# A change to a kernel

A Trainium2 kernel in raw Bass. Each change is traced through the code before it is run; then its result is given, and at the end why.

## The inputs

From the reference program:

~~~python
kernel_name = 'mk_adj_ffn_d1_adj_r2_51ba83'
~~~

The reference program's inputs, by name, type and shape:

~~~text
x: float32 [10000, 128]
adj: float32 [10000, 10000]
L0_gnn_item_feat: float32 [10000, 128]
L0_gnn_W_item: float32 [128, 128]
L0_gnn_b_item: float32 [128]
L0_gnn_W_user: float32 [128, 128]
L0_gnn_b_user: float32 [128]
L0_ffn_gate_w: float32 [128, 8]
L0_ffn_gate_b: float32 [8]
L0_ffn_W1: float32 [8, 128, 256]
L0_ffn_b1: float32 [8, 256]
L0_ffn_W2: float32 [8, 256, 128]
L0_ffn_b2: float32 [8, 128]
~~~

## The kernel

This version passes the check below. Parts that the changes do not touch are left out, as marked.

~~~python
import concourse.bass as bass
from concourse import mybir
from contextlib import ExitStack
import numpy as np
P = 128
N = 10000
D = 128
E = 8
H = 256
HH = H // P
T = 500
NB = N // T
Q = 4
TQ = P
TW = Q * TQ
SQ = 32
KT = N // P
KREM = N - KT * P
CT = 2
NC = KT // CT
NPOS = NC + 1
RAW = 8
SPL = 4
GT = 3
GD = GT * D
NG = KT // GT
NPAIR = NG // 2
ISLOTS = 5
HBANKS = 4
EPS = 1e-5
LO_ROW = 32
GS = 9
LO_REST = 2 * LO_ROW
REST = LO_REST + KREM
assert NC * CT == KT and NG * GT == KT and NPAIR * 2 == NG
assert NPOS % RAW == 0 and NPOS % SPL == 0
def groups_by(p):
    return min(NG + 1, 2 * p // GT + HBANKS) if p >= 0 else 0
def groups_at(p):
    return range(groups_by(p - 1), groups_by(p))
HLAG = 3
def groups_split_at(p):
    return groups_at(0) if p == 0 else groups_at(p - HLAG) if p > HLAG else ()
T_TURN, T_GATE = 0, 15
U_DENSE = 37
STARTS = (13, 20, 23, 28, 34, 39, 42, 48)
DOWNS = (20, 24, 35, 40, 42, 45, 51, 58)
SCALES = (35, 36, 38, 42, 48, 52, 59, 60)
ADDS = (36, 37, 41, 46, 50, 56, 60, 61)
SPREADS = 4
S_SPREAD = (36, 36, 36, 36, 43, 44, 46, 50)
W_SPLIT = 14
WEIGHTS_FROM = 3
A_RELU, A_MOMENTS, A_NORM, A_EXP, A_SEND, A_STORE, A_USER, A_FFN, A_SCALED = 1, 5, 13, 22, 28, 30, 17, 4, 5
V_X1, V_STATS, V_NORM, V_XN, V_LO, V_USTATS, V_UTURN, V_UNORM, V_SCALED = 1, 2, 3, 11, 13, 8, 11, 31, 5
S_ROWS = 7
A_UHIGH, V_ULOW = 33, 34
S_TAIL, S_USER = 13, 25
V_LOGITS, V_PROB, V_COMPARE, V_RANK, V_WEIGHT = 20, 22, 23, 24, 25
P1_TURN, P1_SUSER = 1, 29
P1_GATE, P1_STARTS, P1_DOWNS = 17, (17, 21, 24, 28, 34, 39, 42, 48), (22, 26, 35, 40, 42, 45, 51, 58)
P1_NORM, P1_USER = 15, 21
P1_XN, P1_LO, P1_USTATS, P1_UTURN, P1_LOGITS = 14, 16, 17, 19, 21
def since(engine, semaphore, count):
    if not isinstance(count, int) or count > 0:
        engine.wait_ge(semaphore, count)
def build(nc, adj_main, adj_rem, xT, xR, itemT, item_rem, w_itemT, b_item, w_userT, b_user, gate_w,
          gate_b_rows, w1, b1, w2, b2, ident, before, outT):
    fp32 = mybir.dt.float32
    fp32r = mybir.dt.float32r
    ALU = mybir.AluOpType
    ACT = mybir.ActivationFunctionType
    AX = mybir.AxisListType
    with ExitStack() as ctx:
        def sb(name, shape, dt=fp32):
            return ctx.enter_context(nc.sbuf_tensor(name, shape, dt))
        def bank(name):
            return ctx.enter_context(nc.psum_tensor(name, [P, 512], fp32))
        def sem(name):
            return ctx.enter_context(nc.semaphore(name))
        h_hi = sb("h_hi", [P, (KT + 1) * D], fp32r)
        h_lo = sb("h_lo", [P, KT * D], fp32r)
        with ExitStack() as whole:
            raw = [whole.enter_context(nc.sbuf_tensor(f"raw{s}", [P, CT * T], fp32)) for s in range(RAW)]
# ... lines 85 to 102 left out
        with ExitStack() as whole:
            r_sb = whole.enter_context(nc.sbuf_tensor("r_sb", [P, T], fp32))
            xr_sb = whole.enter_context(nc.sbuf_tensor("xr_sb", [P, Q * D], fp32))
        u_lo = sb("u_lo", [P, T], fp32r)
        u_hi = sb("u_hi", [P, Q * D], fp32r)
        x1_sb = sb("x1_sb", [P, TW])
        o_sb = sb("o_sb", [P, T])
        xn_sb = sb("xn_sb", [P, TW])
        xn_hi = sb("xn_hi", [P, T], fp32r)
        xn_lo = sb("xn_lo", [P, T], fp32r)
        xt_sb = sb("xt_sb", [P, Q * D])
        stats_sb = [sb(f"stats_sb{n}", [TQ, Q * 6]) for n in range(2)]
        moments_sb = [sb(f"moments_sb{n}", [P, SQ]) for n in range(2)]
        turned_sb = [sb(f"turned_sb{n}", [P, SQ]) for n in range(2)]
        mean_sb = [m[:, 0:Q] for m in moments_sb]
        rstd_sb = [m[:, 2 * Q:3 * Q] for m in moments_sb]
# ... lines 119 to 125 left out
        prob_sb = sb("prob_sb", [TQ, Q * E])
        rank_sb = sb("rank_sb", [TQ, Q * E])
        cw_sb = sb("cw_sb", [TQ, Q * E])
        cwT_sb = sb("cwT_sb", [P, SQ])
        with ExitStack() as whole:
            g_sb = [whole.enter_context(nc.sbuf_tensor(f"g_sb{s}", [P, HH * T], fp32)) for s in range(2)]
        g_lo = [sb(f"g_lo{s}", [P, HH * T], fp32r) for s in range(2)]
        with ExitStack() as first_pass:
            items = [first_pass.enter_context(nc.sbuf_tensor(f"items{s}", [P, 2 * GD], fp32)) for s in range(ISLOTS)]
            w_item_sb = first_pass.enter_context(nc.sbuf_tensor("w_item_sb", [P, D], fp32))
            ones_sb = first_pass.enter_context(nc.sbuf_tensor("ones_sb", [P, P], fp32r))
            bias_rows = first_pass.enter_context(nc.sbuf_tensor("bias_rows", [P, GD], fp32r))
        g_hi = [sb(f"g_hi{s}", [P, HH * T], fp32r) for s in range(2)]
        spread_sb = [sb(f"spread_sb{s}", [P, T]) for s in range(SPREADS)]
        t_sb = [sb(f"t_sb{s}", [P, T]) for s in range(2)]
        scales = nc.dram_tensor("scales", (E * Q, TQ), fp32).ap()
        t_moments_rows = nc.dram_tensor("t_moments_rows", (SQ, TQ), fp32).ap()
        u_moments_rows = nc.dram_tensor("u_moments_rows", (SQ, TQ), fp32).ap()
        last_scales = nc.dram_tensor("last_scales", (E * Q, TQ), fp32).ap()
# ... lines 145 to 149 left out
        ps_g = bank("ps_g")
        ps_z = [bank(f"ps_z{j}") for j in range(HH)]
        ps_y = [bank(f"ps_y{s}") for s in range(2)]
        last_y = [ps_y[0], ps_y[1], acc, ps_x]
        ps_h = [ps_v, ps_g, ps_y[0], ps_z[0]]
        w_item_landed = sem("w_item_landed")
        b_item_landed = sem("b_item_landed")
        const_landed = sem("const_landed")
        item_landed = [sem(f"item_landed{s}") for s in range(ISLOTS)]
        bias_hi_ready = sem("bias_hi_ready")
        rest_ready = sem("rest_ready")
        bias_ready = sem("bias_ready")
        h_product = sem("h_product")
        h_hi_ready = sem("h_hi_ready")
        h_ready = sem("h_ready")
        w_hi_ready = sem("w_hi_ready")
        w_ready = sem("w_ready")
        w2_landed = [sem(f"w2_landed{n}") for n in range(-(-E * HH * D // T))]
        power_ready = sem("power_ready")
        raw_landed = [sem(f"raw_landed{s}") for s in range(RAW)]
        hi_ready = sem("hi_ready")
        lo_ready = sem("lo_ready")
        adj_used = sem("adj_used")
# ... lines 173 to 217 left out
        stored = sem("stored")
        block = ctx.enter_context(nc.Block())
        def val(ap):
            return ap.bitcast(fp32)
        def quarters(ap, width):
            return ap.rearrange("p (q c) -> p q c", c=width)
        b_item_raw = xn_sb
        landing = [g_sb[0][:, 0:T], g_sb[0][:, T:2 * T], t_sb[1], x1_sb, o_sb]
        def columns(rows, n):
            return rows[n * Q:(n + 1) * Q, :].rearrange("q t -> (q t)")[0:T].partition_broadcast(P)
        def expert(i, e):
            return i * E + (e - E)
        last_g, last_lo, last_hi = raw[0:SPL], a_lo[0:SPL], a_hi
        def is_last(i):
            return isinstance(i, int) and i == NB
        def at(i, usual, second):
            return second if isinstance(i, int) and i == 1 else usual
        def sum_bank(i):
            return ps_y[1] if isinstance(i, int) and i == 0 else acc
        def scales_at(i):
            return last_scales if is_last(i) else scales
        def scales_of(i, e):
            return scales_at(i).rearrange("(e q) t -> e (q t)", q=Q)[e, 0:T].partition_broadcast(P)
        def y_banks(i):
            return last_y if is_last(i) else ps_y
        def g_places(i):
            return (last_g, last_hi, last_lo) if is_last(i) else (g_sb, g_hi, g_lo)
        def pieces(width):
            return [(landing[n], at, min(T, width - at)) for n, at in enumerate(range(0, width, T))]
        w1_pieces = pieces(E * H)
        w2_pieces = pieces(E * HH * D)
# ... lines 249 to 252 left out
        consts = [(ident_sb, ident), (w_user_sb, w_userT), (b_user_sb, b_user), (gate_w_sb, gate_w),
                  (gate_b_sb, gate_b_rows), (b1_sb, b1), (b2_sb, b2),
                  (before_sb, before)]
        N_CONST = 16 * (len(consts) + len(w1_pieces))
        @block.sync
        def _(sp):
            def load_items(c):
                if c >= ISLOTS:
                    sp.wait_ge(h_product, 2 * (c - ISLOTS) + 2)
                if c < NPAIR:
                    sp.dma_start(items[c % ISLOTS][:, :], itemT[c]).then_inc(item_landed[c % ISLOTS], 16)
                else:
                    sp.dma_start(items[c % ISLOTS][:, 0:P], item_rem).then_inc(item_landed[c % ISLOTS], 16)
            def load_step(i, p):
                s = p % RAW
                since(sp, adj_used, i * NPOS + (p - RAW + 1))
                if p < NC:
                    sp.dma_start(raw[s][:, :], adj_main[i, p]).then_inc(raw_landed[s], 16)
                else:
                    sp.dma_start(raw[s][0:REST, 0:T], adj_rem[i]).then_inc(raw_landed[s], 16)
            def load_xr(i):
                sp.dma_start(xr_sb[0:TQ, :], xR[i]).then_inc(xr_landed, 16)
            def load_x(i):
                sp.dma_start(x_sb[:, :], xT[i]).then_inc(x_landed, 16)
            def spread_tail(i, p):
                if p == S_TAIL:
                    sp.wait_ge(t_stored, i * 16)
                    sp.dma_start(xt_sb[:, 0:T], columns(t_moments_rows, 0)).then_inc(t_spread, 16)
                    sp.dma_start(r_sb[:, :], columns(t_moments_rows, 2)).then_inc(t_spread, 16)
            def spread_moments(i, p):
                if p == at(i, S_USER, P1_SUSER):
                    sp.wait_ge(u_stored, i * 16 + 16)
                    since(sp, xn_ready, i)
                    sp.dma_start(xr_sb[:, 0:T], columns(u_moments_rows, 0)).then_inc(u_spread, 16)
                    sp.dma_start(r_sb[:, :], columns(u_moments_rows, 2)).then_inc(u_spread, 16)
# ... lines 288 to 297 left out
            def spread(i, p):
                for e in range(E):
                    if p != S_SPREAD[e]:
                        continue
                    if e == 0:
                        sp.wait_ge(cw_stored, i * 16)
                    since(sp, scaled, expert(i, e) - (SPREADS - 1))
                    sp.dma_start(spread_sb[e % SPREADS][:, :],
                                 scales_of(i, e)).then_inc(spread_landed[e % SPREADS], 16)
# ... lines 307 to 323 left out
            for p in range(NPOS):
                spread(NB - 1, p + NPOS)
                spread_tail(NB, p)
                spread(NB, p)
            for p in range(NPOS, 2 * NPOS):
                spread(NB, p)
        @block.gpsimd
        def _(pool):
            nc.gpsimd.memset(power_sb[:, :], -0.5).then_inc(power_ready, 1)
            pool.wait_ge(adj_used, WEIGHTS_FROM)
            for dst, src in consts:
                pool.dma_start(dst[:, :], src).then_inc(const_landed, 16)
            for landed, at, width in w1_pieces:
                pool.dma_start(landed[:, 0:width], w1[:, at:at + width]).then_inc(const_landed, 16)
            pool.wait_ge(power_ready, 1)
            def user(i):
                pool.wait_ge(u_var, i + 1)
                nc.gpsimd.tensor_tensor(rstd_sb[0], var_sb[0][:, :], power_sb[:, :], ALU.pow).then_inc(u_rstd, 1)
            def tail(i):
                pool.wait_ge(t_var, i)
                nc.gpsimd.tensor_tensor(rstd_sb[1], var_sb[1][:, :], power_sb[:, :], ALU.pow).then_inc(t_rstd, 1)
            user(0)
            for n, (landed, at, width) in enumerate(w2_pieces):
                pool.wait_ge(w_ready, n + 2)
                pool.dma_start(landed[:, 0:width], w2[:, at:at + width]).then_inc(w2_landed[n], 16)
            with pool.Fori(1, NB) as i:
                tail(i)
                user(i)
            tail(NB)
        @block.scalar
        def _(act):
            act.dma_start(w_item_sb[:, :], w_itemT).then_inc(w_item_landed, 16)
            act.dma_start(b_item_raw[0:1, 0:D], b_item).then_inc(b_item_landed, 16)
            def h_hi_part(b, at, rows, cols, product):
                act.wait_ge(h_product, product)
                nc.scalar.activation(h_hi[0:rows, at], ps_h[b][0:rows, 0:cols], ACT.Copy).then_inc(h_hi_ready, 1)
            def h_hi_group(g):
                if g < NG:
                    h_hi_part(g % HBANKS, slice(g * GD, (g + 1) * GD), P, GD, g + 1)
                else:
                    act.wait_ge(bias_hi_ready, 1)
                    h_hi_part(g % HBANKS, slice(KT * D, (KT + 1) * D), REST, D, g + 1)
            def split_hi(i, p):
                s, q = p % RAW, p % SPL
                act.wait_ge(raw_landed[s], i * (16 * (NPOS // RAW)) + 16 * (p // RAW + 1))
                if not (isinstance(i, int) and i == 0 and p < SPL):
                    act.wait_ge(adj_used, i * NPOS + (p - SPL + 1))
                rows, cols = (P, CT * T) if p < NC else (REST, T)
                nc.scalar.activation(a_hi[q][0:rows, 0:cols], raw[s][0:rows, 0:cols],
                                     ACT.Copy).then_inc(hi_ready, 1)
            def weights(p):
                n, odd = divmod(p - W_SPLIT, 2)
                if p >= W_SPLIT and odd == 0 and n < len(weight_parts):
                    hi, _, landed = weight_parts[n]
                    if n <= len(w1_pieces):
                        act.wait_ge(const_landed, N_CONST)
                    else:
                        act.wait_ge(w2_landed[n - len(w1_pieces) - 1], 16)
                    nc.scalar.activation(hi, landed, ACT.Copy).then_inc(w_hi_ready, 1)
            def user(i, p):
                if p == A_UHIGH:
                    act.wait_ge(u_normed, i + 1)
                    nc.scalar.activation(u_hi[:, 0:T], xn_sb[:, 0:T], ACT.Copy).then_inc(u_hi_ready, 1)
                if p == at(i, A_USER, P1_USER):
                    act.wait_ge(u_turned, i + 1)
                    since(act, u_spread, i * 32)
                    act.dma_start(u_moments_rows.rearrange("r (b j) -> b r j", j=SQ), turned_sb[0][:, :]).then_inc(u_stored, 16)
            def tail(i, p):
                if p == A_RELU:
                    act.wait_ge(adj_used, i * NPOS)
                    nc.scalar.activation(r_sb[:, :], sum_bank(i - 1)[:, 0:T], ACT.Relu, bias=b_user_sb[:, 0:1]).then_inc(relu_ready, 1)
                if p == at(i, A_NORM, P1_NORM):
                    act.wait_ge(xn_ready, i)
                    since(act, z_done, (i - 1) * (E * HH))
                    nc.scalar.activation(xn_hi[:, :], xn_sb[:, 0:T], ACT.Copy).then_inc(xn_hi_ready, 1)
                if p == A_MOMENTS:
                    act.wait_ge(t_squared, i)
                    since(act, t_spread, i * 32 - 32)
                    act.dma_start(t_moments_rows.rearrange("r (b j) -> b r j", j=SQ), turned_sb[1][:, :]).then_inc(t_stored, 16)
                if p == A_EXP:
                    act.wait_ge(shift_ready, i)
                    nc.scalar.activation(exp_sb[:, :], shift_sb[:, :], ACT.Exp).then_inc(exp_ready, 1)
                if p == A_SEND:
                    act.wait_ge(cwT_ready, i)
                    if not is_last(i):
                        since(act, scaled, expert(i, 0))
                    act.dma_start(scales_at(i).rearrange("r (b j) -> b r j", j=SQ), cwT_sb[:, :]).then_inc(cw_stored, 16)
            def gelu(i, e):
                g, _, _ = g_places(i)
                since(act, down_done, expert(i, e) - (len(g) - 1))
                for j in range(HH):
                    act.wait_ge(z_done, i * (E * HH) + (HH * (e - E) + j + 1))
                    nc.scalar.activation(g[e % len(g)][:, j * T:(j + 1) * T], ps_z[j][:, 0:T], ACT.Gelu,
                                         bias=b1_sb[:, e * HH + j:e * HH + j + 1]).then_inc(gelu_ready, 1)
            def high(i, e):
                g, hi, _ = g_places(i)
                act.wait_ge(gelu_ready, i * (E * HH) + (HH * (e - E) + HH))
                nc.scalar.activation(hi[e % len(g)][:, :], g[e % len(g)][:, :], ACT.Copy).then_inc(g_hi_ready, 1)
            def experts(i, p):
                starts = at(i, STARTS, P1_STARTS)
                if p - A_FFN in starts:
                    gelu(i, starts.index(p - A_FFN))
                if p - A_SCALED in starts:
                    high(i, starts.index(p - A_SCALED))
            def finish(i):
                act.wait_ge(added, expert(i, 0))
                act.dma_start(outT[i - 2], o_sb[:, :]).then_inc(stored, 16)
            def one_pass(i, with_tail, with_finish):
                for p in range(NPOS):
                    split_hi(i, p)
                    if not with_tail:
                        for g in groups_split_at(p):
                            h_hi_group(g)
                        weights(p)
                    if with_tail:
                        tail(i, p)
                    if with_finish:
                        experts(i - 1, p + NPOS)
                        if p == A_STORE:
                            finish(i)
# ... lines 444 to 446 left out
            one_pass(0, False, False)
            act.wait_ge(w_ready, len(weight_parts))
            one_pass(1, True, False)
            with act.Fori(2, NB) as i:
# ... lines 451 to 478 left out
            gelu(NB, 7)
            high(NB, 7)
            finish(NB + 1)
            act.wait_ge(stored, 16 * NB)
        @block.vector
        def _(dve):
            nc.vector.memset(val(h_hi[:, KT * D:]), 0.0)
            nc.vector.memset(x1_sb[:, T:], 0.0)
            nc.vector.memset(moments_sb[0][:, :], 0.0)
            nc.vector.memset(moments_sb[1][:, :], 0.0)
            nc.vector.memset(xn_sb[:, T:], 0.0)
            nc.vector.memset(val(bias_rows[:, :]), 0.0)
            nc.vector.memset(val(ones_sb[:, :]), 0.0).then_inc(bias_hi_ready, 1)
            dve.wait_ge(bias_hi_ready, 1)
            nc.vector.memset(val(ones_sb[0:1, :]), 1.0)
            nc.vector.memset(val(ones_sb[LO_ROW:LO_ROW + 1, :]), 1.0)
            dve.wait_ge(b_item_landed, 16)
            bias = b_item_raw[0:1, 0:D].unsqueeze(1).to_broadcast([1, GT, D])
            row_hi = quarters(bias_rows[0:1, 0:GD], D)
            nc.vector.tensor_copy(row_hi, bias).then_inc(bias_hi_ready, 1)
            dve.wait_ge(bias_hi_ready, 2)
            nc.vector.tensor_tensor(quarters(bias_rows[LO_ROW:LO_ROW + 1, 0:GD], D), bias, val(row_hi),
                                    ALU.subtract).then_inc(bias_ready, 1)
            def h_lo_part(b, at, rows, cols, ready):
                dve.wait_ge(h_hi_ready, ready)
                nc.vector.tensor_tensor(h_lo[0:rows, at], ps_h[b][0:rows, 0:cols], val(h_hi[0:rows, at]),
                                        ALU.subtract).then_inc(h_ready, 1)
            def h_lo_group(g):
                if g < NG:
                    h_lo_part(g % HBANKS, slice(g * GD, (g + 1) * GD), P, GD, g + 1)
                else:
                    dve.wait_ge(h_hi_ready, g + 1)
                    rest = h_hi[LO_REST:REST, KT * D:(KT + 1) * D]
                    nc.vector.tensor_tensor(rest, ps_h[g % HBANKS][LO_REST:REST, 0:D], val(rest),
                                            ALU.subtract).then_inc(h_ready, 1)
            def split_lo(i, p):
                s, q = p % RAW, p % SPL
                dve.wait_ge(hi_ready, i * NPOS + (p + 1))
                whole, high = raw[s][:, :], a_hi[q][:, :]
                low = a_lo[s][:, :]
                if p == NC:
                    whole, high = (t[LO_ROW:LO_ROW + KREM, 0:T] for t in (raw[s], a_hi[q]))
                    low = high
                nc.vector.tensor_tensor(low, whole, val(high), ALU.subtract).then_inc(lo_ready, 1)
            def weights(p):
                n, odd = divmod(p - W_SPLIT, 2)
                if p >= W_SPLIT and odd == 1 and n < len(weight_parts):
                    hi, lo, landed = weight_parts[n]
                    dve.wait_ge(w_hi_ready, n + 1)
                    nc.vector.tensor_tensor(lo, landed, val(hi), ALU.subtract).then_inc(w_ready, 1)
            def moments(n, rows, stats_done, moments_done, var_done, count):
                for q in range(Q):
                    last = nc.vector.bn_stats(stats_sb[n][:, q * 6:(q + 1) * 6], rows[:, q * D:(q + 1) * D])
                last.then_inc(stats_done, 1)
                dve.wait_ge(stats_done, count)
                nc.vector.memset(var_sb[n][:, :], 0.0).then_inc(var_clear, 1)
                for q in range(Q):
                    last = nc.vector.bn_aggr(moments_sb[n][:, q:2 * Q:Q], stats_sb[n][:, q * 6:(q + 1) * 6])
                last.then_inc(moments_done, 1)
                dve.wait_ge(moments_done, count)
                nc.vector.tensor_scalar(var_sb[n][:, :], moments_sb[n][:, Q:2 * Q], EPS, None, ALU.add).then_inc(var_done, 1)
            def user(i, p):
                if p == at(i, V_USTATS, P1_USTATS):
                    dve.wait_ge(xr_landed, i * 16 + 16)
                    moments(0, xr_sb[0:TQ, :], u_stats, u_moments, u_var, i + 1)
                if p == at(i, V_UTURN, P1_UTURN):
                    dve.wait_ge(u_rstd, i + 1)
                    since(dve, u_stored, i * 16)
                    nc.vector.transpose(turned_sb[0][:, :], moments_sb[0][:, :]).then_inc(u_turned, 1)
                if p == V_UNORM:
                    dve.wait_ge(u_spread, i * 32 + 32)
                    dve.wait_ge(x_landed, i * 16 + 16)
                    since(dve, logits_done, i)
                    nc.vector.tensor_tensor(xn_sb[:, 0:T], x_sb[:, :], xr_sb[:, 0:T], ALU.subtract).then_inc(u_less, 1)
                    dve.wait_ge(u_less, i + 1)
                    nc.vector.tensor_tensor(xn_sb[:, 0:T], xn_sb[:, 0:T], r_sb[:, :], ALU.mult).then_inc(u_normed, 1)
                if p == V_ULOW:
                    dve.wait_ge(u_hi_ready, i + 1)
                    nc.vector.tensor_tensor(u_lo[:, :], xn_sb[:, 0:T], val(u_hi[:, 0:T]), ALU.subtract).then_inc(u_ready, 1)
            def tail(i, p):
                if p == V_X1:
                    dve.wait_ge(relu_ready, i)
                    dve.wait_ge(x_landed, i * 16)
                    since(dve, added, expert(i, 0) - (E - 1))
                    nc.vector.tensor_tensor(x1_sb[:, 0:T], x_sb[:, :], r_sb[:, :], ALU.add).then_inc(x1_ready, 1)
                if p == V_STATS:
                    dve.wait_ge(t_turned, i)
                    moments(1, ps_v[0:TQ, :], t_stats, t_moments, t_var, i)
                if p == V_NORM:
                    dve.wait_ge(t_rstd, i)
                    since(dve, t_stored, i * 16 - 16)
                    nc.vector.transpose(turned_sb[1][:, :], moments_sb[1][:, :]).then_inc(t_squared, 1)
                if p == at(i, V_XN, P1_XN):
                    dve.wait_ge(t_spread, i * 32)
                    dve.wait_ge(relu_ready, i)
                    nc.vector.tensor_tensor(xn_sb[:, 0:T], x1_sb[:, 0:T], xt_sb[:, 0:T], ALU.subtract).then_inc(t_less, 1)
                    dve.wait_ge(t_less, i)
                    nc.vector.tensor_tensor(xn_sb[:, 0:T], xn_sb[:, 0:T], r_sb[:, :], ALU.mult).then_inc(xn_ready, 1)
                if p == at(i, V_LO, P1_LO):
                    dve.wait_ge(xn_hi_ready, i)
                    nc.vector.tensor_tensor(xn_lo[:, :], xn_sb[:, 0:T], val(xn_hi[:, :]), ALU.subtract).then_inc(xn_lo_ready, 1)
                step = i * GS - GS
                by_e = quarters(logit_sb[:, :], E)
                exp_by_e = quarters(exp_sb[:, :], E)
                prob = quarters(prob_sb[:, :], E)
                if p == at(i, V_LOGITS, P1_LOGITS):
                    dve.wait_ge(logits_done, i)
                    nc.vector.tensor_tensor(logit_sb[:, :], ps_g[0:TQ, 0:Q * E], gate_b_sb[0:TQ, :], ALU.add).then_inc(gate_step, 1)
                    dve.wait_ge(gate_step, step + 1)
                    nc.vector.tensor_reduce(top_sb[:, :], by_e, AX.X, ALU.max).then_inc(gate_step, 1)
                    dve.wait_ge(gate_step, step + 2)
                    nc.vector.tensor_tensor(quarters(shift_sb[:, :], E), by_e, top_sb[:, :].unsqueeze(2).to_broadcast([TQ, Q, E]),
                                            ALU.subtract).then_inc(shift_ready, 1)
                if p == V_PROB:
                    dve.wait_ge(exp_ready, i)
                    nc.vector.tensor_reduce(sum_sb[:, :], exp_by_e, AX.X, ALU.add).then_inc(gate_step, 1)
                    dve.wait_ge(gate_step, step + 3)
                    nc.vector.reciprocal(inv_sb[:, :], sum_sb[:, :]).then_inc(gate_step, 1)
# ... lines 597 to 608 left out
                if p == V_RANK:
# ... lines 610 to 613 left out
                    dve.wait_ge(gate_step, step + 8)
                    nc.vector.tensor_tensor(gt_sb, gt_sb, eq_sb, ALU.add).then_inc(gate_step, 1)
                if p == V_WEIGHT:
                    dve.wait_ge(gate_step, step + 9)
                    nc.vector.tensor_reduce(rank_sb[:, :], gt_sb.rearrange("p (c f) -> p c f", f=E),
                                            AX.X, ALU.add).then_inc(rank_ready, 1)
                    dve.wait_ge(rank_ready, i)
                    nc.vector.scalar_tensor_tensor(out=cw_sb.rearrange("p (e q) -> p q e", q=Q), in0=quarters(rank_sb[:, :], E),
# ... lines 622 to 625 left out
            def low(i, e):
                g, hi, lo = g_places(i)
                dve.wait_ge(g_hi_ready, expert(i, e) + 1)
                nc.vector.tensor_tensor(lo[e % len(g)][:, :], g[e % len(g)][:, :], val(hi[e % len(g)][:, :]),
                                        ALU.subtract).then_inc(g_lo_ready, 1)
            def scale(i, e):
                y = y_banks(i)[e % len(y_banks(i))]
                dve.wait_ge(down_done, expert(i, e) + 1)
                dve.wait_ge(spread_landed[e % SPREADS], i * (16 * E // SPREADS) + 16 * (e // SPREADS + 1 - E // SPREADS))
                since(dve, added, expert(i, e) - 1)
                nc.vector.scalar_tensor_tensor(out=t_sb[e % 2][:, :], in0=y[:, 0:T], scalar=b2_sb[:, e:e + 1],
                                               in1=spread_sb[e % SPREADS][:, :], op0=ALU.add,
                                               op1=ALU.mult).then_inc(scaled, 1)
            def add(i, e):
                dve.wait_ge(scaled, expert(i, e) + 1)
                if e == 0:
                    since(dve, stored, i * 16 - 16)
                    dve.wait_ge(x1_ready, i)
                else:
                    dve.wait_ge(added, expert(i, e))
                nc.vector.tensor_tensor(o_sb[:, :], x1_sb[:, 0:T] if e == 0 else o_sb[:, :], t_sb[e % 2][:, :],
                                        ALU.add).then_inc(added, 1)
            def experts(i, p):
                starts = at(i, STARTS, P1_STARTS)
                if p - V_SCALED in starts:
                    low(i, starts.index(p - V_SCALED))
                if p in SCALES:
                    scale(i, SCALES.index(p))
                if p in ADDS:
                    add(i, ADDS.index(p))
            def one_pass(i, with_tail, with_finish):
                for p in range(NPOS):
                    split_lo(i, p)
                    if not with_tail:
                        for g in groups_split_at(p):
                            h_lo_group(g)
                        weights(p)
                    if with_tail:
                        tail(i, p)
                    if with_finish:
                        experts(i - 1, p + NPOS)
                    if with_tail:
                        experts(i, p)
# ... lines 669 to 723 left out
        def _(pe):
            pe.wait_ge(w_item_landed, 16)
            def h_group(g):
                b, c, half = g % HBANKS, g // 2, g % 2
                tiles = GT if g < NG else 1
                if half == 0:
                    pe.wait_ge(item_landed[c % ISLOTS], 16 * (c // ISLOTS + 1))
                if g >= HBANKS:
                    pe.wait_ge(h_ready, g - HBANKS + 1)
                for k in range(tiles):
                    at = half * GD + k * P
                    nc.tensor.matmul(ps_h[b][:, k * D:(k + 1) * D], items[c % ISLOTS][:, at:at + P],
                                     w_item_sb[:, :], start=(k == 0), stop=False)
                if g == 0:
                    pe.wait_ge(bias_ready, 1)
                nc.tensor.matmul(ps_h[b][:, 0:tiles * D], ones_sb[:, :], bias_rows[:, 0:tiles * D],
                                 start=False, stop=True).then_inc(h_product, 1)
            def h_for(p):
                for g in groups_at(p):
                    h_group(g)
                pe.wait_ge(h_ready, min((CT * p + CT - 1) // GT, NG) + 1 if p < NC else NG + 1)
            def adj_step(i, p):
                q = p % SPL
                pe.wait_ge(lo_ready, i * NPOS + (p + 1))
                if p == NC:
                    nc.tensor.matmul(sum_bank(i)[:, 0:T], h_hi[:, KT * D:(KT + 1) * D], a_hi[q][:, 0:T],
                                     start=False, stop=True).then_inc(adj_used, 1)
                    return
                for c in range(CT):
                    k = p * CT + c
                    w_hi = h_hi[:, k * D:(k + 1) * D]
                    w_lo = h_lo[:, k * D:(k + 1) * D]
                    m_hi = a_hi[q][:, c * T:(c + 1) * T]
                    m_lo = a_lo[p % RAW][:, c * T:(c + 1) * T]
                    nc.tensor.matmul(sum_bank(i)[:, 0:T], w_hi, m_hi, start=(k == 0), stop=False)
                    nc.tensor.matmul(sum_bank(i)[:, 0:T], w_hi, m_lo, start=False, stop=False)
                    last = nc.tensor.matmul(sum_bank(i)[:, 0:T], w_lo, m_hi, start=False, stop=False)
                last.then_inc(adj_used, 1)
            def user(i, p):
                if p == U_DENSE:
                    pe.wait_ge(u_ready, i + 1)
                    nc.tensor.matmul(sum_bank(i)[:, 0:T], w_user_hi[:, :], u_hi[:, 0:T], start=False, stop=False)
                    nc.tensor.matmul(sum_bank(i)[:, 0:T], w_user_hi[:, :], u_lo[:, :], start=False, stop=False)
                    nc.tensor.matmul(sum_bank(i)[:, 0:T], w_user_lo[:, :], u_hi[:, 0:T], start=False, stop=False).then_inc(u_dense, 1)
            def down(i, e):
                banks = y_banks(i)
                since(pe, scaled, expert(i, e) - (len(banks) - 1))
                if isinstance(i, int) and i == 1 and e == 1:
                    pe.wait_ge(relu_ready, 1)
                pe.wait_ge(g_lo_ready, expert(i, e) + 1)
                for j in range(HH):
                    cols = slice((e * HH + j) * D, (e * HH + j + 1) * D)
# ... lines 776 to 780 left out
                    last = nc.tensor.matmul(y, w2_lo[:, cols], hi, start=False, stop=(j == HH - 1))
                last.then_inc(down_done, 1)
            def tail(i, p):
                if p == at(i, T_TURN, P1_TURN):
                    pe.wait_ge(x1_ready, i)
                    for q in range(Q):
                        last = nc.tensor.transpose(ps_v[0:TQ, q * D:(q + 1) * D], x1_sb[:, q * TQ:(q + 1) * TQ],
                                                   ident_sb[:, :])
                    last.then_inc(t_turned, 1)
                if p == at(i, T_GATE, P1_GATE):
                    pe.wait_ge(xn_ready, i)
                    for q in range(Q):
                        last = nc.tensor.matmul(ps_g[0:TQ, q * E:(q + 1) * E], xn_sb[:, q * TQ:(q + 1) * TQ],
                                                gate_w_sb[:, :], start=True, stop=True)
                    last.then_inc(logits_done, 1)
            def up(i, e):
                if e == 0:
                    pe.wait_ge(xn_hi_ready, i)
                for j in range(HH):
                    since(pe, gelu_ready, i * (E * HH) + (HH * (e - E) + j - 1))
# ... lines 801 to 805 left out
                if e == 0:
                    pe.wait_ge(xn_lo_ready, i)
                    for j in range(HH):
                        up_low(e, j)
            def up_low(e, j):
                at = e * H + j * P
                nc.tensor.matmul(ps_z[j][:, 0:T], w1_hi[:, at:at + P], xn_lo[:, :], start=False,
                                 stop=True).then_inc(z_done, 1)
            def experts(i, p):
                starts, downs = at(i, STARTS, P1_STARTS), at(i, DOWNS, P1_DOWNS)
                if p in starts:
                    up(i, starts.index(p))
                if p in downs:
                    down(i, downs.index(p))
            def one_pass(i, with_tail, with_finish):
                for p in range(NPOS):
                    if p == 0 and with_finish:
                        pe.wait_ge(relu_ready, i)
                    if not with_tail:
                        h_for(p)
                    if not with_tail and p == U_DENSE:
                        pe.wait_ge(w_ready, 1)
                    adj_step(i, p)
                    if with_tail:
# ... lines 830 to 835 left out
            one_pass(0, False, False)
            pe.wait_ge(w_ready, len(weight_parts))
            one_pass(1, True, False)
            with pe.Fori(2, NB) as i:
# ... lines 840 to 866 left out
def kernel(x, adj, L0_gnn_item_feat, L0_gnn_W_item, L0_gnn_b_item, L0_gnn_W_user, L0_gnn_b_user, L0_ffn_gate_w,
# ... lines 868 to 872 left out
    x, adj, item, w_item, b_item, w_user, b_user, gate_w, gate_b, w1, b1, w2, b2 = (
        _np.asarray(a) for a in (x, adj, L0_gnn_item_feat, L0_gnn_W_item, L0_gnn_b_item, L0_gnn_W_user, L0_gnn_b_user,
                                 L0_ffn_gate_w, L0_ffn_gate_b, L0_ffn_W1, L0_ffn_b1, L0_ffn_W2, L0_ffn_b2))
    eye = _np.eye(P, dtype=_np.float32)
    before = _np.tril(_np.ones((E, E), _np.float32), -1)
# ... lines 878 to 880 left out
    for at in (0, LO_ROW, LO_REST):
        adj_rem[:, at:at + KREM] = blocks[:, :, KT * P:].transpose(0, 2, 1)
        item_rem[:, at:at + KREM] = item[KT * P:].T
    rows = _np.zeros((NB, TW, D), _np.float32)
    rows[:, :T] = x.reshape(NB, T, D)
    arrays = {
# ... lines 887 to 897 left out
        "gate_b_rows": _np.broadcast_to(_np.tile(gate_b, Q), (P, Q * E)),
# ... lines 899 to 907 left out
    args = [nc.dram_tensor(name, a.shape, _mybir.dt.from_np(a.dtype), kind="ExternalInput").ap()
            for name, a in arrays.items()]
    args.append(nc.dram_tensor("out", (NB, D, T), _mybir.dt.float32, kind="ExternalOutput").ap())
# ... lines 911 to 914 left out
~~~

## The check

Each version is built for the chip and then run in the instruction-level simulator with its race detector on. The run must end, and the outputs must be finite and agree with the reference within bounds. A version can fail by a data race, a semaphore race, a deadlock, NaN or inf, wrong values, a read of memory that it has not written, or a refusal by the build. The simulator fills memory that was never written with NaN and refuses most reads of bytes that still belong to an earlier tile.

## Change 1, to the kernel above

~~~diff
--- before.py
+++ after.py
@@ -39,8 +39,8 @@
 def groups_at(p):
     return range(groups_by(p - 1), groups_by(p))
 HLAG = 3
-def groups_split_at(p):
-    return groups_at(0) if p == 0 else groups_at(p - HLAG) if p > HLAG else ()
+def groups_split_at(p, lag):
+    return groups_at(0) if p == 0 else groups_at(p - lag) if p > lag else ()
 T_TURN, T_GATE = 0, 15
 U_DENSE = 37
 STARTS = (13, 20, 23, 28, 34, 39, 42, 48)
@@ -59,8 +59,8 @@
 V_LOGITS, V_PROB, V_COMPARE, V_RANK, V_WEIGHT = 20, 22, 23, 24, 25
 P1_TURN, P1_SUSER = 1, 29
 P1_GATE, P1_STARTS, P1_DOWNS = 17, (17, 21, 24, 28, 34, 39, 42, 48), (22, 26, 35, 40, 42, 45, 51, 58)
-P1_NORM, P1_USER = 15, 21
-P1_XN, P1_LO, P1_USTATS, P1_UTURN, P1_LOGITS = 14, 16, 17, 19, 21
+P1_MOMENTS, P1_NORM, P1_USER = 7, 15, 21
+P1_STATS, P1_TURNED, P1_XN, P1_LO, P1_USTATS, P1_UTURN, P1_LOGITS = 3, 5, 14, 16, 17, 19, 21
 def since(engine, semaphore, count):
     if not isinstance(count, int) or count > 0:
         engine.wait_ge(semaphore, count)
@@ -109,6 +109,8 @@
         o_sb = sb("o_sb", [P, T])
         xn_sb = sb("xn_sb", [P, TW])
         xn_hi = sb("xn_hi", [P, T], fp32r)
+        with ExitStack() as whole:
+            last_h_sum = whole.enter_context(nc.sbuf_tensor("last_h_sum", [P, GD], fp32))
         xn_lo = sb("xn_lo", [P, T], fp32r)
         xt_sb = sb("xt_sb", [P, Q * D])
         stats_sb = [sb(f"stats_sb{n}", [TQ, Q * 6]) for n in range(2)]
@@ -129,12 +131,16 @@
         cwT_sb = sb("cwT_sb", [P, SQ])
         with ExitStack() as whole:
             g_sb = [whole.enter_context(nc.sbuf_tensor(f"g_sb{s}", [P, HH * T], fp32)) for s in range(2)]
+        with ExitStack() as whole:
+            whole.enter_context(nc.sbuf_tensor("first_g", [P, HH * T], fp32))
+            h_sum = [whole.enter_context(nc.sbuf_tensor(f"h_sum{b}", [P, GD], fp32)) for b in range(2)]
         g_lo = [sb(f"g_lo{s}", [P, HH * T], fp32r) for s in range(2)]
         with ExitStack() as first_pass:
             items = [first_pass.enter_context(nc.sbuf_tensor(f"items{s}", [P, 2 * GD], fp32)) for s in range(ISLOTS)]
             w_item_sb = first_pass.enter_context(nc.sbuf_tensor("w_item_sb", [P, D], fp32))
-            ones_sb = first_pass.enter_context(nc.sbuf_tensor("ones_sb", [P, P], fp32r))
-            bias_rows = first_pass.enter_context(nc.sbuf_tensor("bias_rows", [P, GD], fp32r))
+            bias_sb = first_pass.enter_context(nc.sbuf_tensor("bias_sb", [P, D], fp32))
+            h_sum.append(first_pass.enter_context(nc.sbuf_tensor("h_sum2", [P, GD], fp32)))
+            h_sum.append(last_h_sum)
         g_hi = [sb(f"g_hi{s}", [P, HH * T], fp32r) for s in range(2)]
         spread_sb = [sb(f"spread_sb{s}", [P, T]) for s in range(SPREADS)]
         t_sb = [sb(f"t_sb{s}", [P, T]) for s in range(2)]
@@ -156,9 +162,9 @@
         b_item_landed = sem("b_item_landed")
         const_landed = sem("const_landed")
         item_landed = [sem(f"item_landed{s}") for s in range(ISLOTS)]
-        bias_hi_ready = sem("bias_hi_ready")
+        h_clear = sem("h_clear")
         rest_ready = sem("rest_ready")
-        bias_ready = sem("bias_ready")
+        h_summed = sem("h_summed")
         h_product = sem("h_product")
         h_hi_ready = sem("h_hi_ready")
         h_ready = sem("h_ready")
@@ -221,7 +227,6 @@
             return ap.bitcast(fp32)
         def quarters(ap, width):
             return ap.rearrange("p (q c) -> p q c", c=width)
-        b_item_raw = xn_sb
         landing = [g_sb[0][:, 0:T], g_sb[0][:, T:2 * T], t_sb[1], x1_sb, o_sb]
         def columns(rows, n):
             return rows[n * Q:(n + 1) * Q, :].rearrange("q t -> (q t)")[0:T].partition_broadcast(P)
@@ -330,22 +335,38 @@
         @block.gpsimd
         def _(pool):
             nc.gpsimd.memset(power_sb[:, :], -0.5).then_inc(power_ready, 1)
-            pool.wait_ge(adj_used, WEIGHTS_FROM)
-            for dst, src in consts:
-                pool.dma_start(dst[:, :], src).then_inc(const_landed, 16)
-            for landed, at, width in w1_pieces:
-                pool.dma_start(landed[:, 0:width], w1[:, at:at + width]).then_inc(const_landed, 16)
-            pool.wait_ge(power_ready, 1)
             def user(i):
                 pool.wait_ge(u_var, i + 1)
                 nc.gpsimd.tensor_tensor(rstd_sb[0], var_sb[0][:, :], power_sb[:, :], ALU.pow).then_inc(u_rstd, 1)
             def tail(i):
                 pool.wait_ge(t_var, i)
                 nc.gpsimd.tensor_tensor(rstd_sb[1], var_sb[1][:, :], power_sb[:, :], ALU.pow).then_inc(t_rstd, 1)
-            user(0)
-            for n, (landed, at, width) in enumerate(w2_pieces):
-                pool.wait_ge(w_ready, n + 2)
-                pool.dma_start(landed[:, 0:width], w2[:, at:at + width]).then_inc(w2_landed[n], 16)
+            def h_low(g):
+                b = g % HBANKS
+                pool.wait_ge(h_hi_ready, g + 1)
+                at = slice(g * GD, (g + 1) * GD)
+                nc.gpsimd.tensor_tensor(h_lo[:, at], h_sum[b][:, :], val(h_hi[:, at]),
+                                        ALU.subtract).then_inc(h_ready, 1)
+            def load_weights():
+                pool.wait_ge(adj_used, WEIGHTS_FROM)
+                for dst, src in consts:
+                    pool.dma_start(dst[:, :], src).then_inc(const_landed, 16)
+                for landed, at, width in w1_pieces:
+                    pool.dma_start(landed[:, 0:width], w1[:, at:at + width]).then_inc(const_landed, 16)
+            pool.wait_ge(power_ready, 1)
+            for p in range(NPOS):
+                for g in groups_split_at(p, HLAG + 1):
+                    if g < NG:
+                        h_low(g)
+                if p == WEIGHTS_FROM + HLAG + 1:
+                    load_weights()
+                if p == V_USTATS + 1:
+                    user(0)
+                n, odd = divmod(p - W_SPLIT - 6, 2)
+                if odd == 0 and 0 <= n < len(w2_pieces):
+                    landed, at, width = w2_pieces[n]
+                    pool.wait_ge(w_ready, n + 2)
+                    pool.dma_start(landed[:, 0:width], w2[:, at:at + width]).then_inc(w2_landed[n], 16)
             with pool.Fori(1, NB) as i:
                 tail(i)
                 user(i)
@@ -353,15 +374,15 @@
         @block.scalar
         def _(act):
             act.dma_start(w_item_sb[:, :], w_itemT).then_inc(w_item_landed, 16)
-            act.dma_start(b_item_raw[0:1, 0:D], b_item).then_inc(b_item_landed, 16)
-            def h_hi_part(b, at, rows, cols, product):
-                act.wait_ge(h_product, product)
-                nc.scalar.activation(h_hi[0:rows, at], ps_h[b][0:rows, 0:cols], ACT.Copy).then_inc(h_hi_ready, 1)
+            act.dma_start(bias_sb[:, :], b_item[0, 0:D].partition_broadcast(P)).then_inc(b_item_landed, 16)
+            def h_hi_part(b, at, rows, cols, summed):
+                act.wait_ge(h_summed, summed)
+                nc.scalar.activation(h_hi[0:rows, at], h_sum[b][0:rows, 0:cols], ACT.Copy).then_inc(h_hi_ready, 1)
             def h_hi_group(g):
                 if g < NG:
                     h_hi_part(g % HBANKS, slice(g * GD, (g + 1) * GD), P, GD, g + 1)
                 else:
-                    act.wait_ge(bias_hi_ready, 1)
+                    act.wait_ge(h_clear, 1)
                     h_hi_part(g % HBANKS, slice(KT * D, (KT + 1) * D), REST, D, g + 1)
             def split_hi(i, p):
                 s, q = p % RAW, p % SPL
@@ -396,7 +417,7 @@
                     act.wait_ge(xn_ready, i)
                     since(act, z_done, (i - 1) * (E * HH))
                     nc.scalar.activation(xn_hi[:, :], xn_sb[:, 0:T], ACT.Copy).then_inc(xn_hi_ready, 1)
-                if p == A_MOMENTS:
+                if p == at(i, A_MOMENTS, P1_MOMENTS):
                     act.wait_ge(t_squared, i)
                     since(act, t_spread, i * 32 - 32)
                     act.dma_start(t_moments_rows.rearrange("r (b j) -> b r j", j=SQ), turned_sb[1][:, :]).then_inc(t_stored, 16)
@@ -432,7 +453,7 @@
                 for p in range(NPOS):
                     split_hi(i, p)
                     if not with_tail:
-                        for g in groups_split_at(p):
+                        for g in groups_split_at(p, HLAG + 1):
                             h_hi_group(g)
                         weights(p)
                     if with_tail:
@@ -482,35 +503,26 @@
             act.wait_ge(stored, 16 * NB)
         @block.vector
         def _(dve):
-            nc.vector.memset(val(h_hi[:, KT * D:]), 0.0)
+            nc.vector.memset(val(h_hi[:, KT * D:]), 0.0).then_inc(h_clear, 1)
             nc.vector.memset(x1_sb[:, T:], 0.0)
             nc.vector.memset(moments_sb[0][:, :], 0.0)
             nc.vector.memset(moments_sb[1][:, :], 0.0)
             nc.vector.memset(xn_sb[:, T:], 0.0)
-            nc.vector.memset(val(bias_rows[:, :]), 0.0)
-            nc.vector.memset(val(ones_sb[:, :]), 0.0).then_inc(bias_hi_ready, 1)
-            dve.wait_ge(bias_hi_ready, 1)
-            nc.vector.memset(val(ones_sb[0:1, :]), 1.0)
-            nc.vector.memset(val(ones_sb[LO_ROW:LO_ROW + 1, :]), 1.0)
             dve.wait_ge(b_item_landed, 16)
-            bias = b_item_raw[0:1, 0:D].unsqueeze(1).to_broadcast([1, GT, D])
-            row_hi = quarters(bias_rows[0:1, 0:GD], D)
-            nc.vector.tensor_copy(row_hi, bias).then_inc(bias_hi_ready, 1)
-            dve.wait_ge(bias_hi_ready, 2)
-            nc.vector.tensor_tensor(quarters(bias_rows[LO_ROW:LO_ROW + 1, 0:GD], D), bias, val(row_hi),
-                                    ALU.subtract).then_inc(bias_ready, 1)
-            def h_lo_part(b, at, rows, cols, ready):
-                dve.wait_ge(h_hi_ready, ready)
-                nc.vector.tensor_tensor(h_lo[0:rows, at], ps_h[b][0:rows, 0:cols], val(h_hi[0:rows, at]),
-                                        ALU.subtract).then_inc(h_ready, 1)
-            def h_lo_group(g):
-                if g < NG:
-                    h_lo_part(g % HBANKS, slice(g * GD, (g + 1) * GD), P, GD, g + 1)
-                else:
-                    dve.wait_ge(h_hi_ready, g + 1)
-                    rest = h_hi[LO_REST:REST, KT * D:(KT + 1) * D]
-                    nc.vector.tensor_tensor(rest, ps_h[g % HBANKS][LO_REST:REST, 0:D], val(rest),
-                                            ALU.subtract).then_inc(h_ready, 1)
+            def h_group(g):
+                rows, tiles = (P, GT) if g < NG else (REST, 1)
+                dve.wait_ge(h_product, g + 1)
+                if g >= HBANKS:
+                    dve.wait_ge(h_ready, g - HBANKS + 1)
+                nc.vector.tensor_tensor(quarters(h_sum[g % HBANKS][0:rows, 0:tiles * D], D),
+                                        quarters(ps_h[g % HBANKS][0:rows, 0:tiles * D], D),
+                                        bias_sb[0:rows, :].unsqueeze(1).to_broadcast([rows, tiles, D]),
+                                        ALU.add).then_inc(h_summed, 1)
+            def rest_low():
+                dve.wait_ge(h_hi_ready, NG + 1)
+                rest = h_hi[LO_REST:REST, KT * D:(KT + 1) * D]
+                nc.vector.tensor_tensor(rest, h_sum[NG % HBANKS][LO_REST:REST, 0:D], val(rest),
+                                        ALU.subtract).then_inc(rest_ready, 1)
             def split_lo(i, p):
                 s, q = p % RAW, p % SPL
                 dve.wait_ge(hi_ready, i * NPOS + (p + 1))
@@ -561,10 +573,10 @@
                     dve.wait_ge(x_landed, i * 16)
                     since(dve, added, expert(i, 0) - (E - 1))
                     nc.vector.tensor_tensor(x1_sb[:, 0:T], x_sb[:, :], r_sb[:, :], ALU.add).then_inc(x1_ready, 1)
-                if p == V_STATS:
+                if p == at(i, V_STATS, P1_STATS):
                     dve.wait_ge(t_turned, i)
                     moments(1, ps_v[0:TQ, :], t_stats, t_moments, t_var, i)
-                if p == V_NORM:
+                if p == at(i, V_NORM, P1_TURNED):
                     dve.wait_ge(t_rstd, i)
                     since(dve, t_stored, i * 16 - 16)
                     nc.vector.transpose(turned_sb[1][:, :], moments_sb[1][:, :]).then_inc(t_squared, 1)
@@ -657,8 +669,10 @@
                 for p in range(NPOS):
                     split_lo(i, p)
                     if not with_tail:
-                        for g in groups_split_at(p):
-                            h_lo_group(g)
+                        for g in groups_split_at(p, HLAG):
+                            h_group(g)
+                        if p == NC:
+                            rest_low()
                         weights(p)
                     if with_tail:
                         tail(i, p)
@@ -729,19 +743,19 @@
                 if half == 0:
                     pe.wait_ge(item_landed[c % ISLOTS], 16 * (c // ISLOTS + 1))
                 if g >= HBANKS:
-                    pe.wait_ge(h_ready, g - HBANKS + 1)
+                    pe.wait_ge(h_summed, g - HBANKS + 1)
                 for k in range(tiles):
                     at = half * GD + k * P
-                    nc.tensor.matmul(ps_h[b][:, k * D:(k + 1) * D], items[c % ISLOTS][:, at:at + P],
-                                     w_item_sb[:, :], start=(k == 0), stop=False)
-                if g == 0:
-                    pe.wait_ge(bias_ready, 1)
-                nc.tensor.matmul(ps_h[b][:, 0:tiles * D], ones_sb[:, :], bias_rows[:, 0:tiles * D],
-                                 start=False, stop=True).then_inc(h_product, 1)
+                    last = nc.tensor.matmul(ps_h[b][:, k * D:(k + 1) * D], items[c % ISLOTS][:, at:at + P],
+                                            w_item_sb[:, :], start=(k == 0), stop=(k == tiles - 1))
+                last.then_inc(h_product, 1)
             def h_for(p):
                 for g in groups_at(p):
                     h_group(g)
-                pe.wait_ge(h_ready, min((CT * p + CT - 1) // GT, NG) + 1 if p < NC else NG + 1)
+                if p < NC:
+                    pe.wait_ge(h_ready, (CT * p + CT - 1) // GT + 1)
+                else:
+                    pe.wait_ge(rest_ready, 1)
             def adj_step(i, p):
                 q = p % SPL
                 pe.wait_ge(lo_ready, i * NPOS + (p + 1))
~~~

### Trace

Step 1. Inventory, in diff order.
- `groups_split_at` takes a lag.
- `P1_MOMENTS` 7, `P1_STATS` 3 and `P1_TURNED` 5 are new.
- `last_h_sum` (1536 B) is allocated and freed just before `xn_lo`.
- A placeholder `first_g` (4000 B) and `h_sum0/1` go just before `g_lo`.
- `ones_sb` and `bias_rows` give way to `bias_sb` and `h_sum2`.
- Semaphores: `bias_hi_ready` and `bias_ready` go, `h_clear` and `h_summed` come; `rest_ready` gains users.
- Pool: `h_low` for groups 0..25, `load_weights`, `user(0)` and the w2 loads, all in a 40-position loop.
- ACT: bias DMA broadcast to 128 partitions; hi copied from `h_sum`; lag 4; moments DMA moved.
- DVE: memset increments `h_clear`; `h_group` adds the bias; `rest_low`; stats and transpose moved in pass 1.
- PE: bias matmul removed; waits on `h_summed` and `rest_ready`.

Step 2. Schedule numbers. NG=26, NC=39, NPOS=40, and `groups_by(p)` = min(27, 2p//3+4). PE issues groups 0..3 at p=0, 4 at p=2, 5 at p=3, 6 at p=5, 26 at p=35. DVE sums them at 0, 5, 6, 8, 38. ACT and Pool take them at 0, 6, 7, 9, 39, and Pool skips 26. ACT runs `h_hi_group(26)` at p=39, the last position, so no group is lost. `h_ready` ends at 26, while `h_for(38)` asks 77//3+1=26 and `h_group(26)` asks 23. No wait asks for 27, because p=39 now uses `rest_ready`.

Step 3. Does the start block? PE issues groups 0..3 with no wait except items and `w_item_landed`, then waits for `h_ready` 1. DVE passes `split_lo(0,0)` after ACT's first split and sums as `h_product` arrives. ACT waits for `h_summed`, Pool for `h_hi_ready`. The chain runs forward only.

Step 4. Middle trips. PE step 6 needs `h_ready` 5, so group 4. ACT copies it at position 6, after `split_hi(0,6)`, which needs `adj_used` 3. Group 6 is needed at step 9 and ACT copies it at position 9, needing `adj_used` 6. Group 8: step 12, ACT position 12, `adj_used` 9. ACT never needs the step that waits for it. DVE `h_group(4)` at p=5 needs `h_ready` 1, which PE itself needed for step 0.

Step 5. Can Pool's other waits hold up `h_low`? `load_weights` at p=7 needs `adj_used` 3, whose step 2 needs only groups 0 and 1. `user(0)` at p=9 comes after `h_low(6)` and needs `u_var` 1 from DVE position 8; DVE then needs `u_rstd` at 11. The w2 load n sits at 20+2n and needs `w_ready` n+2, made at DVE position 17+2n. That position rests on ACT position about 17+2n, so PE step about 13+2n, whose groups Pool handled before position 20+2n. ACT needs `w2_landed[n]` at 26+2n. These all run forward.

Step 6. Last trip. ACT p=39: `split_hi` needs `adj_used` 36, then `h_hi_group(26)` with `h_summed` 27 from DVE p=38. DVE p=39: `split_lo`, then `rest_low` with `h_hi_ready` 27, then `rest_ready` 1. PE waits for that before its last step. Group 26 itself was issued at p=35 once `h_summed` reached 23. No cycle.

Step 7. Is `h_sum` overwritten early? DVE rewrites slot g%4 after `h_ready` g-3, that is after Pool read group g-4; Pool had waited for `h_hi_ready` g-3, so ACT's read is over too. PSUM: PE rewrites `ps_h[b]` after `h_summed` g-3, DVE being the sole reader now. Pool touches no PSUM. Closed by `pe.wait_ge(h_summed, g - HBANKS + 1)`.

Step 8. Aliases. `h_sum0/1` lie 4000..7072 B past the base of `g_sb`, inside `g_sb[1]`; of `g_sb`, weights land in `g_sb[0]` only. First-pass bytes: 15360+512+512+1536=17920, as before the change. `g_hi` plus the four spreads take at least 16000, `t_sb[0]` ends at 18000 or later, so the landing buffer `t_sb[1]` is clear of `h_sum2`. `last_h_sum` fits in the 2000 B of `xn_lo`. Their pass-1 writers: ACT `gelu(1,1)` follows `z_done`, hence PE after `h_ready` 26; `xn_lo` follows `relu_ready`, hence PE too; `spread_sb[3]`, over `bias_sb` and `w_item_sb`, follows `cw_stored` 16, hence DVE in pass 1; `t_sb[0]` is written by DVE after its wait for `h_hi_ready` 27. Every old reader is upstream.

Step 9. Removed waits. `bias_hi_ready` also ordered the memsets of `moments_sb`, `x1_sb` and `xn_sb` before later DVE use. Now they precede `h_group(0)`, whose `h_summed` feeds ACT, Pool and `h_ready` 1, which DVE waits for at p=5. The first use of moments is p=8. The Trainium skill's VectorE page lists a semaphore among what removes the stale read of a same-engine read-after-write, and this chain supplies one. ACT's write into the cleared tail of `h_hi` has `act.wait_ge(h_clear, 1)`.

Step 10. PSUM flags. Only k=0 has `start=True`; k=1 and k=2 write disjoint columns. The skill's PSUM page says the first clears the bits of the whole bank over the written quadrants, so the later ones overwrite. Dropping the covering bias matmul leaves columns 0..255 without their own `stop`; that page says the last flag has no observable effect. Values stand.

Step 11. Operands. `h_group` has one PSUM input and one SBUF input, partitions from 0. `rest_low` has both SBUF inputs starting at partition 64, one quadrant. `h_low` is SBUF only and each core stays on its own partitions. Its fp32r output on Pool is new; the Trainium skill does not say it is refused. `bias_sb` is filled by DMA, with `dve.wait_ge(b_item_landed, 16)` ahead of its first read, and the broadcast has the form of `scales_of`.

Step 12. Values. The old ones-rows added the bias to every output row, and so does the add over 80 rows. Rows 64..79 become the sum minus hi; rows 80..127 stay zero.

Step 13. Pass-1 moves. PE turns at 1, DVE stats at 3, Pool `tail(1)`, DVE transpose at 5, ACT DMA at 7, SP at 13, DVE `xn` at 14: still in order. Pool's local name `at` hides the function only where Pool never calls it. Parts of `one_pass`, `tail`, `down` and `kernel` are left out and not relied on.

Step 14. Weighing. No fault was found. The riskiest access is Pool's read of `h_sum` against DVE's rewrite, closed by `dve.wait_ge(h_ready, g - HBANKS + 1)`. What remains is the new Pool fp32r write and the partial `stop`. The forecast is a pass.

Verdict before the run: it passes the check (chance of passing: 85 in 100).

### Result

The version passed the check.

## Why change 1 passed

A near version failed with a data race:

~~~text
RaceCondition: Serialization hazard (Pool instruction with Q7 core 4 reading SBUF partitions 64-79 then Pool instruction with Q7 core 0 reading SBUF partitions 64-79): the earlier instruction is Pool instruction #51 and engine Pool is only synchronized with Pool instructions through #49 when the current instruction issues; two Q7 cores both reading, or both writing, the same 16 SBUF partitions at the same time can corrupt data and hang the Pool engine (seen on trn2 hardware). Make the Pool engine wait for the earlier instruction's completion before it issues the current one.
Earlier instruction:
[cut]
~~~

From that version to this one:

~~~diff
--- before.py
+++ after.py
@@ -345,12 +345,7 @@
                 b = g % HBANKS
                 pool.wait_ge(h_hi_ready, g + 1)
-                if g < NG:
-                    at = slice(g * GD, (g + 1) * GD)
-                    nc.gpsimd.tensor_tensor(h_lo[:, at], h_sum[b][:, :], val(h_hi[:, at]),
-                                            ALU.subtract).then_inc(h_ready, 1)
-                else:
-                    rest = h_hi[LO_REST:REST, KT * D:(KT + 1) * D]
-                    nc.gpsimd.tensor_tensor(rest, h_sum[b][LO_REST:REST, 0:D], val(rest),
-                                            ALU.subtract).then_inc(h_ready, 1)
+                at = slice(g * GD, (g + 1) * GD)
+                nc.gpsimd.tensor_tensor(h_lo[:, at], h_sum[b][:, :], val(h_hi[:, at]),
+                                        ALU.subtract).then_inc(h_ready, 1)
             def load_weights():
                 pool.wait_ge(adj_used, WEIGHTS_FROM)
@@ -362,5 +357,6 @@
             for p in range(NPOS):
                 for g in groups_split_at(p, HLAG + 1):
-                    h_low(g)
+                    if g < NG:
+                        h_low(g)
                 if p == WEIGHTS_FROM + HLAG + 1:
                     load_weights()
@@ -523,4 +519,9 @@
                                         bias_sb[0:rows, :].unsqueeze(1).to_broadcast([rows, tiles, D]),
                                         ALU.add).then_inc(h_summed, 1)
+            def rest_low():
+                dve.wait_ge(h_hi_ready, NG + 1)
+                rest = h_hi[LO_REST:REST, KT * D:(KT + 1) * D]
+                nc.vector.tensor_tensor(rest, h_sum[NG % HBANKS][LO_REST:REST, 0:D], val(rest),
+                                        ALU.subtract).then_inc(rest_ready, 1)
             def split_lo(i, p):
                 s, q = p % RAW, p % SPL
@@ -671,4 +672,6 @@
                         for g in groups_split_at(p, HLAG):
                             h_group(g)
+                        if p == NC:
+                            rest_low()
                         weights(p)
                     if with_tail:
@@ -750,5 +753,8 @@
                 for g in groups_at(p):
                     h_group(g)
-                pe.wait_ge(h_ready, min((CT * p + CT - 1) // GT, NG) + 1 if p < NC else NG + 1)
+                if p < NC:
+                    pe.wait_ge(h_ready, (CT * p + CT - 1) // GT + 1)
+                else:
+                    pe.wait_ge(rest_ready, 1)
             def adj_step(i, p):
                 q = p % SPL
~~~

The place most likely to break was the work moved onto Pool. In this version every Pool compute operand starts at partition 0. `h_low` reads `h_sum[b][:, :]` and `val(h_hi[:, at])`, so each Q7 core keeps its own 16 partitions from one instruction to the next. The guard `if g < NG:` keeps this true. The leftover group goes to DVE in `rest_low`, whose SBUF operands all start at `LO_REST`, 64.

The near version let Pool do that group on `h_hi[LO_REST:REST, ...]` and `h_sum[b][LO_REST:REST, 0:D]`. Cores are counted from the operand's start, so core 0 read partitions 64-79. An earlier start-0 instruction, likely `h_low(25)` since the message names only #51, had core 4 reading them. Pool was synchronized only through #49. `h_hi_ready` 27 rests on `h_summed` 27, for which DVE itself waits on `h_ready` 23, and on ACT's wait for `adj_used` 36, whose step 35 asks for `h_ready` 24. Neither reaches `h_ready` 26, so it does not show that `h_low(25)` has finished.

The deciding rule comes from the message: two unsynchronized Q7 cores must not both read the same 16 partitions. The skill's GPSIMD page adds that consecutive Pool instructions are no barrier between cores.

Moving the group also required PE's last step to wait on `rest_ready`, since `h_ready` now ends at 26. It does.

The trace in hindsight. The forecast was right. Step 11 decided it, with "`h_low` is SBUF only and each core stays on its own partitions". It did not say that this rests on start partition 0, nor that Pool skipping group 26 is what keeps it so. Step 14 then ranked the `h_sum` rewrite as the riskiest access, although the near run broke on core-to-partition mapping.

Recounted: groups 4, 5, 6 and 26 at DVE 5, 6, 8, 38 and ACT 6, 7, 9, 39; `h_for(38)` asks 26; first-pass bytes 17920. 

The result settles, for build and simulator, the doubts about the fp32r output on Pool and the partial `stop`. The chip was not run. Step 13 set aside the left-out lines of `one_pass`, `tail`, `down` and `kernel`.

To carry over. When work moves to Pool, compare the start partition of each operand with those of neighbouring Pool instructions.
